# A change to a kernel

A Trainium2 kernel in raw Bass. Each change is traced through the code before it is run; then its result is given, and at the end why.

## The inputs

From the reference program:

~~~python
kernel_name = 'mk_vit_tower_d1_tok_img768_r4_dd4955'
~~~

The reference program's inputs, by name, type and shape:

~~~text
x: float32 [64, 3, 112, 112]
L0_tok_ln_gamma: float32 [3840]
L0_tok_ln_beta: float32 [3840]
L0_tok_W: float32 [3840, 192]
L0_tok_b: float32 [192]
L0_attn_w_attn: float32 [192, 576]
L0_attn_b_attn: float32 [576]
L0_attn_w_proj: float32 [192, 192]
L0_attn_b_proj: float32 [192]
L0_ffn_Ws: float32 [192, 8]
L0_ffn_bs: float32 [8]
L0_ffn_W1: float32 [8, 192, 768]
L0_ffn_b1: float32 [8, 768]
L0_ffn_W2: float32 [8, 768, 192]
L0_ffn_b2: float32 [8, 192]
~~~

## The kernel

This version passes the check below. Parts that the changes do not touch are left out, as marked.

~~~python
from collections import namedtuple
from contextlib import ExitStack
import concourse.bass as bass
from concourse import mybir
from concourse.alu_op_type import AluOpType as ALU
F32 = mybir.dt.float32
BF16 = mybir.dt.bfloat16
I32 = mybir.dt.int32
U32 = mybir.dt.uint32
ACT = mybir.ActivationFunctionType
AX = mybir.AxisListType.X
IMAGES, CH, SIDE, PATCH = 64, 3, 112, 16
GRID = SIDE // PATCH
SEQ = GRID * GRID
TOKENS = IMAGES * SEQ
DIM = 192
HALF = DIM // 2
HEADS, DH = 12, 16
HEAD_PAIRS = HEADS // 2
GROUPS = (slice(0, 4), slice(4, HEADS))
SMALL, LARGE = 4 * DH, 8 * DH
EXPERTS, FFN = 8, 768
SHIFTS = 5
PATCH_DIM = PATCH * PATCH * SHIFTS * CH
LN_EPS = 1e-5
# ... lines 26 to 32 stand in the diff
MULTIPLICITIES = (5, 4, 3, 1)
TILE = 128
TILES = (TOKENS + EXPERTS * (TILE - 1)) // TILE
FT = FFN // 128
FH = FT // 2
ROW = 2 * DIM
VALUES = 5
INDEX, PROB = slice(0, 2), slice(2, 5)
SKIP = 8192
Step = namedtuple("Step", "n half par quad ring")
def window():
# ... lines 44 to 51 left out
    for m in MULTIPLICITIES:
# ... lines 53 to 55 left out
        rows = -(-len(mine) // CHUNKS)
        multiplicity += [m] * rows
        base += rows
    return place, multiplicity
WINDOW, MULTIPLICITY = window()
KROWS = len(MULTIPLICITY)
_at = 0
def _columns(n):
    global _at
    _at += n
    return slice(_at - n, _at)
# ... lines 67 to 69 left out
C_HEADS = (_columns(4), _columns(8))
# ... lines 71 to 79 left out
C_WIDTH = _at
def at_least(eng, sem, value):
    if not isinstance(value, int) or value > 0:
        eng.wait_ge(sem, value)
def fixed_steps(i, count):
    def at(k):
        n = i + k
        return Step(n, n // 2, n % 2, n // 4, n % 4) if 0 <= n < count else None
    return at
def moving_steps(j, u):
    def at(k):
        c = 5 + u + k
        return Step(j * 4 + c, j * 2 + c // 2, c % 2, j + c // 4, c % 4)
    return at
def blocks_loop(eng, body):
    trips = (BLOCKS - 8) // 4
    for i in range(-3, 5):
        body(fixed_steps(i, BLOCKS))
# ... lines 98 to 100 left out
    for i in range(5 + 4 * trips, BLOCKS - 1):
        body(fixed_steps(i, BLOCKS))
def pairs_loop(eng, body, block_body, blocks_first=False):
    for i in range(-1, 5):
        steps = [(body, fixed_steps(i, PAIRS))]
        if 0 <= i < 4:
            steps.insert(0 if blocks_first else 1, (block_body, fixed_steps(BLOCKS - 1 + i, BLOCKS)))
        for step, at in steps:
            step(at)
# ... lines 110 to 122 left out
def build(nc, consts, xcol, wtok, gamma, beta, tok_b, wqkv, wproj, wrouter, w1, w2, b2, out):
    assert PAIRS % 4 == 0 and TILES % 4 == 0
    with ExitStack() as ctx:
        def sb(name, shape, dt=F32):
            return ctx.enter_context(nc.sbuf_tensor(name, shape, dt))
        def bank(name):
            return ctx.enter_context(nc.psum_tensor(name, [128, 512], F32))
# ... lines 130 to 134 left out
        cst = sb("cst", [128, C_WIDTH])
        ident = cst[:, C_IDENT]
# ... lines 137 to 143 left out
        wqkv_sb = sb("wqkv_sb", [HALF + 1, 2, 3 * DIM])
        wproj_sb = sb("wproj_sb", [HALF + 1, 2, DIM])
        wrouter_sb = sb("wrouter_sb", [HALF + 1, 2, EXPERTS])
# ... lines 147 to 153 left out
        sqr = [sb(f"sqr{i}", [KROWS, 128]) for i in range(2)]
        c0_half = sb("c0_half", [128, DIM])
        tok_st = sb("tok_st", [128, 2])
        tok_m2 = sb("tok_m2", [128, 1])
        tok_var = sb("tok_var", [128, 1])
        tok_rs = sb("tok_rs", [128, 1])
        hb = [sb(f"hb{i}", [128, DIM]) for i in range(2)]
        bn1, mv1, ve1, rs1 = (sb(n, [128, k]) for n, k in (("bn1", 6), ("mv1", 2), ("ve1", 1), ("rs1", 1)))
        bn2, mv2, ve2, rs2 = (sb(n, [128, k]) for n, k in (("bn2", 6), ("mv2", 2), ("ve2", 1), ("rs2", 1)))
        xn = [sb(f"xn{i}", [128, DIM]) for i in range(2)]
# ... lines 164 to 171 stand in the diff
        ss = sb("ss", [128, HEADS, SEQ])
# ... lines 173 to 189 stand in the diff
        r_den = sb("r_den", [128, PAIRS])
        r_prob = sb("r_prob", [128, PAIRS])
        r_eq = sb("r_eq", [128, PAIRS, EXPERTS])
        r_w = sb("r_w", [128, PAIRS, EXPERTS])
        r_wm = sb("r_wm", [128, PAIRS])
        r_ohb = sb("r_ohb", [128, PAIRS, EXPERTS], BF16)
        before_b = sb("before_b", [128, 128], BF16)
        valid_b = sb("valid_b", [128, 128], BF16)
        iota_b = sb("iota_b", [128, 128], BF16)
        one1 = sb("one1", [128, EXPERTS * PAIRS])
# ... lines 200 to 233 left out
        w1s = [x_mem[0:HALF + 1, 2 * i:2 * i + 2].rearrange("k a f -> k (a f)")[:, 0:2 * FFN]
               .rearrange("k (a f) -> k a f", a=2) for i in range(2)]
        g = [sb(f"g{i}", [128, ROW]) for i in range(4)]
        gT = sb("gT", [HALF + 1, 2, 128])
# ... lines 238 to 252 left out
        xp_done = sem("xp_done")
        sq_done, sqr_done, tok_mm = sem("sq_done"), sem("sqr_done"), sem("tok_mm")
        st_done, m2_done, var_done, tok_rstd, hb_done = (
            sem("st_done"), sem("m2_done"), sem("var_done"), sem("tok_rstd"), sem("hb_done"))
        bn1_done, mv1_done, ve1_done, rs1_done, xn_done = (
            sem("bn1_done"), sem("mv1_done"), sem("ve1_done"), sem("rs1_done"), sem("xn_done"))
        t1_mm, xnT_done, qk_mm, v_mm, qk_sb, km_done, v_sb = (
            sem("t1_mm"), sem("xnT_done"), sem("qk_mm"), sem("v_mm"), sem("qk_sb"), sem("km_done"), sem("v_sb"))
        s_mm, smax, ssub, p_done, pt_mm, pt_sb = (
            sem("s_mm"), sem("smax"), sem("ssub"), sem("p_done"), sem("pt_mm"), sem("pt_sb"))
        pv_mm, rden_done, o_done, t2_mm, oT_done, pj_mm = (
            sem("pv_mm"), sem("rden_done"), sem("o_done"), sem("t2_mm"), sem("oT_done"), sem("pj_mm"))
# ... lines 265 to 267 left out
        t3_mm, x2T_done, lg_mm, lg_done = sem("t3_mm"), sem("x2T_done"), sem("lg_mm"), sem("lg_done")
# ... lines 269 to 271 left out
        index_ready, index_placed = sem("index_ready"), sem("index_placed")
        prob_ready, prob_placed, prob_read = sem("prob_ready"), sem("prob_placed"), sem("prob_read")
        eid_done, idx_done = sem("eid_done"), sem("idx_done")
        w1_in = [sem(f"w1_in{i}") for i in range(2)]
        g_in = [sem(f"g_in{i}") for i in range(4)]
        gt_mm, gT_done, up_mm, gelu_done, down_mm = (
            sem("gt_mm"), sem("gT_done"), sem("up_mm"), sem("gelu_done"), sem("down_mm"))
        yb_done, res_done = sem("yb_done"), sem("res_done")
        g_at_done, s_at_done = sem("g_at_done"), sem("s_at_done")
        res_out = [sem(f"res_out{i}") for i in range(2)]
# ... lines 282 to 287 stand in the diff
            for n in range(0, PAIRS, 8):
                for v in range(values.start, values.stop):
                    ins = eng.tensor_tensor(tile_v[:, n:n + 8, v, :], tile_oh[:, n:n + 8, :],
                                            vals[:, n:n + 8, v].unsqueeze(2).to_broadcast([128, 8, TILES]), ALU.mult)
                ins.then_inc(ready, 1)
        block = ctx.enter_context(nc.Block())
        @block.sync
        def _(sp):
            for c in range(CHUNKS):
                sp.dma_start(wt_in[:, c], wtok[:, c]).then_inc(wt_in_sem[c], 16)
            def load_x(b):
                at_least(sp, tok_mm, b.n - 3)
                at_least(sp, sq_done, b.n - 3)
                src = xcol[bass.ds(b.n, 1)].rearrange("a k c t -> (a k) c t")
                sp.dma_start(xt[b.ring][:], src).then_inc(x_in[b.ring], 16)
            def store_embedding(b):
                sp.wait_ge(hb_done, b.n + 1)
                rows = LAST_ROWS if isinstance(b.n, int) and b.n == BLOCKS - 1 else 128
                sp.dma_start(h0_dram[bass.ds(b.n * 128, rows), :], hb[b.par][0:rows, :]).then_inc(hb_out[b.par], 16)
# ... lines 307 to 312 left out
            def load_second_layer(p):
                if isinstance(p.n, int) and p.n == 0:
                    sp.wait_ge(c0_half_mm, 1)
                    sp.wait_ge(centred, CHUNKS)
                    sp.dma_start(b2_sb[:], b2.unsqueeze(0).to_broadcast([128, EXPERTS, DIM])).then_inc(w2_in, 16)
                width = EXPERTS * FT * DIM // PAIRS
                part = bass.ds(p.n * width, width)
                sp.dma_start(w2_sb[:].rearrange("k e f d -> k (e f d)")[:, part],
                             w2.rearrange("k e f d -> k (e f d)")[:, part]).then_inc(w2_in, 16)
            def load_embedding(p):
                if isinstance(p.n, int) and p.n == 0:
                    for i in range(2):
                        sp.wait_ge(hb_out[i], 16 * ((BLOCKS + 1 - i) // 2))
                at_least(sp, h1_done, p.n - 3)
                for a in range(2):
                    sp.dma_start(h0[p.ring][a * SLOT:a * SLOT + SEQ, :],
                                 h0_dram[bass.ds(p.n * PAIR_TOKENS + a * SEQ, SEQ), :]).then_inc(h0_in[p.ring], 16)
            def store_rows(p):
                sp.wait_ge(xn2_done, p.n + 1)
                for a in range(2):
                    sp.dma_start(rows_dram[bass.ds(p.n * PAIR_TOKENS + a * SEQ, SEQ), :],
                                 row[p.par][a * SLOT:a * SLOT + SEQ, :]).then_inc(row_out[p.par], 16)
            def body(pair):
                if p := pair(-1):
                    load_embedding(p)
                if p := pair(0):
                    load_second_layer(p)
                if p := pair(-3):
# ... lines 341 to 343 left out
            def tile_body(tile):
                if t := tile(2):
                    at_least(sp, up_mm, 2 * (t.n - 1))
                    e = sp.value_load(eid[0:1, bass.ds(t.n, 1)], min_val=0, max_val=EXPERTS - 1)
                    sp.dma_start(w1s[t.par][:], w1[bass.ds(e, 1)].rearrange("e k c f -> (e k) c f"))\
# ... lines 349 to 354 left out
        def _(pe):
            def sum_beta(first):
                for s in range(SHIFTS):
                    for i in range(2):
                        c = first + i
                        if s == 0:
                            pe.wait_ge(wt_in_sem[c], 16)
                        mm = pe.matmul(c0_ps[i * 64:(i + 1) * 64, 0:DIM],
                                       bet[:, c, s:s + 1].to_broadcast([KROWS, 64]), wt_in[:, c, s, :],
                                       start=(first == 0 and s == 0), stop=(first == CHUNKS - 2 and s == SHIFTS - 1))
                return mm
# ... lines 366 to 368 left out
            for c in range(CHUNKS):
                if c % 2 == 0 and c + 2 < CHUNKS:
                    last = sum_beta(c + 2)
                    if c + 4 == CHUNKS:
                        last.then_inc(c0_half_mm, 1)
                pe.wait_ge(weff_step, 2 * (SHIFTS - 1) * (c // 2 + 1) - 1 + c % 2)
                mm = pe.matmul(c1_ps[:, 0:DIM], ones[0:KROWS, :], weff[:, c, 0:DIM],
                               start=(c == 0), stop=(c == CHUNKS - 1))
            mm.then_inc(c1_mm, 1)
            def fold_beta():
                pe.wait_ge(c0_half_sb, 1)
                pe.wait_ge(consts_in, 16)
                pe.matmul(c0_ps[:, 256:256 + DIM], cst[:, C_PICK].to_broadcast([128, 128]), c0_half[:, :],
                          start=True, stop=False)
                pe.matmul(c0_ps[:, 256:256 + DIM], ones[0:1, :], tokb[:, :], start=False, stop=True).then_inc(c0_mm, 1)
            def tokens(b):
                pe.wait_ge(x_in[b.ring], 16 * (b.quad + 1))
                at_least(pe, hb_done, b.n - 3)
                y = y_ps[b.ring]
                for c in range(CHUNKS):
                    if isinstance(b.n, int) and b.n == 0:
                        pe.wait_ge(centred, c + 1)
                    pe.matmul(y[:, 0:DIM + 1], xt[b.ring][:, c, :], weff[:, c, :],
                              start=(c == 0), stop=(c == CHUNKS - 1))
                pe.wait_ge(sqr_done, b.n + 1)
                pe.matmul(y[:, DIM + 1:DIM + 2], sqr[b.par][:, :], cst[0:KROWS, C_MEAN],
                          start=True, stop=True).then_inc(tok_mm, 1)
            def turn(src, dst, n, ready, done):
                pe.wait_ge(ready, n + 1)
                for k in range(2):
                    mm = pe.transpose(dst[0:HALF, k * 128:(k + 1) * 128],
                                      src[:, k * HALF:(k + 1) * HALF], ident)
                mm.then_inc(done, 1)
            def block_body(block):
                if b := block(0):
                    tokens(b)
                    if isinstance(b.n, int) and b.n == 0:
                        fold_beta()
                if b := block(-3):
# ... lines 408 to 444 stand in the diff
                pe.wait_ge(km_done, p.n + 1)
                for gr in range(2):
                    at_least(pe, pt_sb, 2 * p.n - 1 + gr)
# ... lines 448 to 457 stand in the diff
            def turn_probs(p, gr):
                pe.wait_ge(p_done, 2 * p.n + 1 + gr)
                for i in range(heads_of(gr) // 2):
                    h = GROUPS[gr].start + 2 * i
                    mm = pe.transpose(s_ps[gr][:, i * 128:(i + 1) * 128],
                                      pr[:, h:h + 2, :].rearrange("p h t -> p (h t)"), ident)
# ... lines 464 to 476 stand in the diff
                at_least(pe, h1_done, p.n)
                for k in range(2):
                    kr = HALF + 1 - k
                    mm = pe.matmul(pj_ps, oT[0:kr, k, :], wproj_sb[0:kr, k, :],
                                   start=(k == 0), stop=(k == 1))
                mm.then_inc(pj_mm, 1)
            def router(p):
                pe.wait_ge(x2T_done, p.n + 1)
# ... lines 485 to 495 stand in the diff
                if p := pair(-1):
                    scores(p)
                if p := pair(-2):
                    if isinstance(p.n, int) and p.n == 0:
                        pe.wait_ge(hb_done, BLOCKS)
                    at_least(pe, oT_done, p.n)
                    turn(o, t2_ps, p.n, o_done, t2_mm)
                if p := pair(-3):
# ... lines 504 to 509 stand in the diff
                if p := pair(-1):
                    turn_probs(p, 0)
                if p := pair(-2):
                    project(p)
                if p := pair(-1):
                    turn_probs(p, 1)
                if p := pair(-3):
                    router(p)
                if p := pair(-1):
# ... lines 519 to 523 left out
            pe.matmul(s_ps[1][:, 0:PAIRS * EXPERTS], valid_b[:, :], flat, start=True, stop=True)\
                .then_inc(r_sb, 1)
            def place(values, dst, ready, done):
                for n in range(PAIRS):
                    if n % 8 == 0:
                        pe.wait_ge(slots_ready, n // 8 + 1)
                        pe.wait_ge(ready, n // 8 + 1)
                    mm = pe.matmul(dst[:, 0:TILES * (values.stop - values.start)], slot_oh[:, n, :],
                                   tile_v[:, n, values, :].rearrange("p v t -> p (v t)"),
                                   start=(n == 0), stop=(n == PAIRS - 1))
# ... lines 534 to 540 stand in the diff
                at_least(pe, gT_done, t.n)
                for k in range(2):
                    mm = pe.transpose(t3_ps[0:HALF, k * 128:(k + 1) * 128],
                                      g[t.ring][:, k * HALF:(k + 1) * HALF], ident)
                mm.then_inc(gt_mm, 1)
            def up(t):
                pe.wait_ge(gT_done, t.n + 1)
                if isinstance(t.n, int) and t.n == 1:
                    pe.wait_ge(prob_read, 1)
                pe.wait_ge(w1_in[t.par], 16 * (t.half + 1))
                for hb in range(2):
                    at_least(pe, gelu_done, 2 * (t.n - 2) + 1 + hb)
                    for i in range(FH):
                        f = hb * FH + i
                        for k in range(2):
                            kr = HALF + 1 - k
                            mm = pe.matmul(h_ps[t.par][hb][:, i * TILE:(i + 1) * TILE],
                                           w1s[t.par][0:kr, k, f * 128:(f + 1) * 128], gT[0:kr, k, :],
                                           start=(k == 0), stop=(k == 1))
                    mm.then_inc(up_mm, 1)
            def down(t):
                e = pe.value_load(eid[0:1, bass.ds(t.n, 1)], min_val=0, max_val=EXPERTS - 1)
                at_least(pe, yb_done, t.n - 1)
                for f in range(FT):
                    if f % FH == 0:
                        pe.wait_ge(gelu_done, 2 * t.n + 1 + f // FH)
                    mm = pe.matmul(out_ps[t.par][:, 0:DIM], hT[t.par][:, f, :],
                                   w2_sb[:, bass.ds(e, 1), f, :].rearrange("p e d -> p (e d)"),
                                   start=(f == 0), stop=(f == FT - 1))
                mm.then_inc(down_mm, 1)
            def tile_body(tile):
                if t := tile(0):
                    up(t)
                    if isinstance(t.n, int) and t.n == 0:
                        place(PROB, v_ps, prob_ready, prob_placed)
# ... lines 576 to 582 left out
        def _(act):
            act.dma_start(cst[:], consts).then_inc(consts_in, 16)
# ... lines 585 to 592 left out
            act.wait_ge(c0_half_mm, 1)
            act.copy(c0_half[:], c0_ps[:, 0:DIM]).then_inc(c0_half_sb, 1)
            act.dma_start(wqkv_sb[:], wqkv).then_inc(wq_in, 16)
            act.dma_start(wproj_sb[:], wproj).then_inc(wq_in, 16)
            act.dma_start(wrouter_sb[:], wrouter).then_inc(wq_in, 16)
            def square(b):
                act.wait_ge(x_in[b.ring], 16 * (b.quad + 1))
                at_least(act, sqr_done, b.n - 1)
                act.activation(sq[b.par][:], xt[b.ring][:], ACT.Square).then_inc(sq_done, 1)
            def copy_block(b):
# ... lines 603 to 613 stand in the diff
                act.copy(dst[0:HALF, :, :].rearrange("k a t -> k (a t)"), src[0:HALF, 0:256]).then_inc(done, 1)
            def exps(p, gr):
                act.wait_ge(ssub, 2 * p.n + 1 + gr)
                at_least(act, pt_mm, 2 * p.n - 1 + gr)
# ... lines 618 to 627 stand in the diff
                    act.wait_ge(pt_mm, 2 * p.n + 1 + gr)
                    first, pairs = GROUPS[gr].start // 2, heads_of(gr) // 2
                    act.copy(prT[:, first:first + pairs, :].rearrange("p h s -> p (h s)"),
                             s_ps[gr][:, 0:pairs * 128]).then_inc(pt_sb, 1)
            act.wait_ge(init_done, 1)
            def block_body(block):
                if b := block(2):
                    square(b)
                if b := block(-3):
# ... lines 637 to 643 stand in the diff
                if p := pair(-1):
                    exps(p, 0)
                if p := pair(-3):
                    copy_turned(x2T, t3_ps, t3_mm, lg_mm, p.n, x2T_done)
# ... lines 648 to 655 stand in the diff
            def gelus(t):
                h_ps = ((s0_ps, s1_ps), (qk_ps, v_ps))
                at_least(act, down_mm, t.n - 1)
                for hb in range(2):
                    act.wait_ge(up_mm, 2 * t.n + 1 + hb)
                    act.activation(hT[t.par][:, hb * FH:(hb + 1) * FH, :].rearrange("p f t -> p (f t)"),
                                   h_ps[t.par][hb][:, 0:FH * TILE], ACT.Gelu).then_inc(gelu_done, 1)
            def copy_rows(t):
                act.wait_ge(gt_mm, t.n + 1)
                at_least(act, up_mm, 2 * t.n)
                act.copy(gT[0:HALF, :, :].rearrange("k a t -> k (a t)"), t3_ps[0:HALF, 0:256]).then_inc(gT_done, 1)
            def tile_body(tile):
                if t := tile(0):
                    gelus(t)
                if t := tile(1):
                    copy_rows(t)
            tiles_loop(act, tile_body)
        @block.gpsimd
        def _(pool):
            for x in h0:
                x_zero = pool.memset(x[:], 0.0)
            x_zero.then_inc(h0_zero, 1)
# ... lines 678 to 692 stand in the diff
                pool.tensor_tensor(ve[:], mv[:, 1:2], cst[:, C_EPS], ALU.add).then_inc(ve_sem, 1)
                pool.wait_ge(ve_sem, n + 1)
                pool.tensor_tensor(rs[:], ve[:], cst[:, C_POWER], ALU.pow).then_inc(done, 1)
            def token_deviation(p):
                pool.wait_ge(st_done, p.n + 1)
                pool.tensor_tensor(tok_m2[:], tok_st[:, 0:1], tok_st[:, 0:1], ALU.mult).then_inc(m2_done, 1)
                pool.wait_ge(m2_done, p.n + 1)
                pool.tensor_tensor(tok_var[:], tok_st[:, 1:2], tok_m2[:], ALU.subtract).then_inc(var_done, 1)
                pool.wait_ge(var_done, p.n + 1)
                pool.tensor_tensor(tok_rs[:], tok_var[:], cst[:, C_POWER], ALU.pow).then_inc(tok_rstd, 1)
# ... lines 703 to 707 left out
            def body(pair):
                if p := pair(0):
                    mask_k(p)
                if p := pair(-2):
# ... lines 712 to 718 left out
            def gather(t):
                at_least(pool, res_done, t.n - 3)
                apart(pool)
                pool.tensor_copy(g_at[t.ring][:], gather_at[:, bass.ds(t.n, 1)]).then_inc(g_at_done, 1)
                pool.wait_ge(g_at_done, t.n + 1)
                apart(pool)
                pool.indirect_dma_start(g[t.ring][:, :], None, rows_dram[:, :],
                                        bass.IndirectOffsetOnAxis(ap=g_at[t.ring][:, 0:1], axis=0))\
                    .then_inc(g_in[t.ring], 16)
            def scatter(t):
                pool.wait_ge(res_done, t.n + 1)
                at_least(pool, res_out[t.par], t.half * 16)
                apart(pool)
                pool.tensor_copy(s_at[t.par][:], scatter_at[:, bass.ds(t.n, 1)]).then_inc(s_at_done, 1)
                pool.wait_ge(s_at_done, t.n + 1)
                apart(pool)
                pool.indirect_dma_start(out_rows, bass.IndirectOffsetOnAxis(ap=s_at[t.par][:, 0:1], axis=0),
# ... lines 736 to 745 left out
        def _(dve):
            dve.memset(ones[:], 1.0)
            dve.memset(one1[:], 1.0)
            for x in (*xp, oT, x2T, gT):
                dve.memset(x[HALF:HALF + 1, :, :], 1.0)
            dve.memset(pr[:, :, SEQ:SLOT], 0.0)
            dve.memset(r_prev[:, 0:1], 0.0)
            for v in vb:
                dve.memset(v[0:SLOT, :, :, DH + 1:2 * DH + 2], 0.0)
                dve.memset(v[SLOT:128, :, :, 0:DH + 1], 0.0)
                dve.memset(v[0:SLOT, :, :, DH:DH + 1], 1.0)
                last = dve.memset(v[SLOT:128, :, :, 2 * DH + 1:2 * DH + 2], 1.0)
            last.then_inc(init_done, 1)
            dve.wait_ge(gb_in, 16 * 3)
            step = 0
            for first in range(0, CHUNKS, 2):
                for s in range(1, SHIFTS):
                    for c in (first, first + 1):
# ... lines 764 to 767 left out
                        dve.scalar_tensor_tensor(out=weff[:, c, 0:DIM], in0=wt_in[:, c, s, :],
                                                 scalar=gam[:, c, s:s + 1], in1=weff[:, c, 0:DIM],
                                                 op0=ALU.mult, op1=ALU.add).then_inc(weff_step, 1)
                        step += 1
            dve.wait_ge(consts_in, 16)
            for c in range(CHUNKS):
                dve.tensor_copy(weff[:, c, DIM:DIM + 1], cst[0:KROWS, C_MEAN])
            dve.wait_ge(c1_mm, 1)
            dve.tensor_scalar(c1[:], c1_ps[:, 0:DIM], cst[:, C_MEAN], None, ALU.mult).then_inc(c1_sb, 1)
            dve.wait_ge(c1_sb, 1)
            for c in range(CHUNKS):
                dve.tensor_tensor(weff[:, c, 0:DIM], weff[:, c, 0:DIM], c1[0:KROWS, :], ALU.subtract)\
                    .then_inc(centred, 1)
            dve.tensor_copy(valid_b[:], cst[:, C_VALID].to_broadcast([128, 128]))
            dve.tensor_copy(before_b[:], cst[:, C_BEFORE])
# ... lines 783 to 802 stand in the diff
                dve.tensor_reduce(sqr[b.par][:, :], sq[b.par][:].rearrange("k c t -> k t c"), AX, ALU.add).then_inc(sqr_done, 1)
            def shift_scores(p):
                for gr in range(2):
                    heads = GROUPS[gr]
                    dve.wait_ge(s_mm, 2 * p.n + 1 + gr)
                    v = s_ps[gr][:, 0:heads_of(gr) * SEQ].rearrange("p (h t) -> p h t", t=SEQ)
                    dve.tensor_reduce(smx[:, heads], v, AX, ALU.max).then_inc(smax, 1)
                    dve.wait_ge(smax, 2 * p.n + 1 + gr)
                    at_least(dve, p_done, 2 * p.n - 1 + gr)
                    dve.tensor_tensor(ss[:, heads, :], v,
                                      smx[:, heads].unsqueeze(2).to_broadcast([128, heads_of(gr), SEQ]),
                                      ALU.subtract).then_inc(ssub, 1)
# ... lines 815 to 821 stand in the diff
                v = v_ps[:, 0:DIM].rearrange("p (a h d) -> p a h d", a=2, h=HEAD_PAIRS)
                dve.tensor_copy(vb[p.par][0:SLOT, :, :, 0:DH], v[0:SLOT])
                dve.tensor_copy(vb[p.par][SLOT:128, :, :, DH + 1:2 * DH + 1], v[SLOT:128])\
                    .then_inc(v_sb, 1)
            def statistics(p, src, bn, mv, src_done, bn_sem, mv_sem):
                dve.wait_ge(src_done, p.n + 1)
                dve.bn_stats(bn[:], src).then_inc(bn_sem, 1)
                dve.wait_ge(bn_sem, p.n + 1)
                apart(dve)
                dve.bn_aggr(mv[:], bn[:]).then_inc(mv_sem, 1)
            def add_residual(p):
                dve.wait_ge(pj_mm, p.n + 1)
                dve.wait_ge(h0_in[p.ring], 32 * (p.quad + 1))
                at_least(dve, row_out[p.par], p.half * 32)
                at_least(dve, t3_mm, p.n - 1)
                dve.tensor_tensor(row[p.par][:, DIM:ROW], pj_ps, h0[p.ring][:], ALU.add).then_inc(h1_done, 1)
                statistics(p, row[p.par][:, DIM:ROW], bn2, mv2, h1_done, bn2_done, mv2_done)
            def second_norm(p):
                dve.wait_ge(mv2_done, p.n + 1)
                dve.wait_ge(rs2_done, p.n + 1)
                dve.tensor_scalar(row[p.par][:, 0:DIM], row[p.par][:, DIM:ROW], mv2[:, 0:1], rs2[:, 0:1],
                                  ALU.subtract, ALU.mult).then_inc(xn2_done, 1)
            def token_statistics(b):
                dve.wait_ge(tok_mm, b.n + 1)
                y = y_ps[b.ring]
                dve.tensor_copy(tok_st[:, 0:1], y[:, DIM:DIM + 1])
                dve.tensor_scalar(tok_st[:, 1:2], y[:, DIM + 1:DIM + 2], LN_EPS, None, ALU.add).then_inc(st_done, 1)
            def embed(b):
                if isinstance(b.n, int) and b.n == 0:
                    dve.wait_ge(c0_mm, 1)
                    dve.tensor_copy(c0[:], c0_ps[:, 256:256 + DIM]).then_inc(c0_sb, 1)
                    dve.wait_ge(c0_sb, 1)
                dve.wait_ge(tok_rstd, b.n + 1)
                at_least(dve, hb_out[b.par], b.half * 16)
                dve.scalar_tensor_tensor(out=hb[b.par][:], in0=y_ps[b.ring][:, 0:DIM], scalar=tok_rs[:, 0:1], in1=c0[:],
                                         op0=ALU.mult, op1=ALU.add).then_inc(hb_done, 1)
                statistics(b, hb[b.par][:], bn1, mv1, hb_done, bn1_done, mv1_done)
            def first_norm(b):
                dve.wait_ge(mv1_done, b.n + 1)
                at_least(dve, t1_mm, b.n - 1)
                dve.wait_ge(rs1_done, b.n + 1)
                dve.tensor_scalar(xn[b.par][:], hb[b.par][:], mv1[:, 0:1], rs1[:, 0:1],
                                  ALU.subtract, ALU.mult).then_inc(xn_done, 1)
# ... lines 865 to 875 left out
            def body(pair):
                if p := pair(-2):
                    normalise_mix(p)
                if p := pair(-3):
                    second_norm(p)
                if p := pair(-1):
                    shift_scores(p)
                if p := pair(0):
                    copy_v(p)
                if p := pair(-2):
                    add_residual(p)
                if p := pair(-3):
# ... lines 888 to 890 left out
            def step_(ins):
                done[0] += 1
                ins.then_inc(r_step, 1)
                dve.wait_ge(r_step, done[0])
            def over_experts(x):
                return x.unsqueeze(2).to_broadcast([128, PAIRS, EXPERTS])
            dve.wait_ge(lg_done, PAIRS)
# ... lines 898 to 900 left out
            step_(dve.tensor_tensor(r_w[:], r_eq[:],
                                    cst[:, C_FIRST].unsqueeze(1).to_broadcast([128, PAIRS, EXPERTS]), ALU.mult))
# ... lines 903 to 905 left out
            dve.tensor_copy(vals[:, :, 0], cst[:, C_TOKEN].to_broadcast([128, PAIRS]))
            dve.tensor_copy(vals[:, :, 1], cst[:, C_PAIR])
# ... lines 908 to 911 left out
            step_(dve.tensor_tensor_scan(r_cum[:].rearrange("p e a -> p (e a)"), one1[:],
                                         r_tot[:].rearrange("p e a -> p (e a)"), 0.0, ALU.mult, ALU.add))
# ... lines 914 to 919 left out
            step_(dve.tensor_tensor_scan(r_end[:], one1[:, 0:EXPERTS], r_nt[:], 0.0, ALU.mult, ALU.add))
            step_(dve.tensor_tensor(r_ends[:], r_end[:].unsqueeze(1).to_broadcast([128, TILES, EXPERTS]),
                                    cst[:, C_IOTA][:, 0:TILES].unsqueeze(2).to_broadcast([128, TILES, EXPERTS]),
# ... lines 923 to 926 left out
            step_(dve.scalar_tensor_tensor(out=r_base[:], in0=r_start[:], scalar=float(TILE), in1=r_prev[:],
                                           op0=ALU.mult, op1=ALU.subtract))
            step_(dve.tensor_tensor(r_off2[:], r_cum[:], r_base[:].unsqueeze(2).to_broadcast([128, EXPERTS, PAIRS]),
                                    ALU.add))
            step_(dve.tensor_tensor(r_off3[:], before, r_off2[:].rearrange("p e a -> p a e"), ALU.add))
            step_(dve.tensor_tensor(r_pos4[:], r_off3[:], r_ohb[:], ALU.mult))
# ... lines 933 to 937 left out
            step_(dve.scalar_tensor_tensor(out=r_div[:], in0=r_divi[:], scalar=1.0,
                                           in1=cst[:, C_JUNK].to_broadcast([128, PAIRS]),
                                           op0=ALU.mult, op1=ALU.add))
            dve.tensor_tensor(tile_oh[:], r_div[:].unsqueeze(2).to_broadcast([128, PAIRS, TILES]),
                              iota_b[:, 0:TILES].unsqueeze(1).to_broadcast([128, PAIRS, TILES]), ALU.is_equal)\
                .then_inc(places_done, 1)
            for n in range(0, PAIRS, 8):
                dve.tensor_tensor(slot_oh[:, n:n + 8, :], r_mod[:, n:n + 8].unsqueeze(2).to_broadcast([128, 8, 128]),
                                  iota_b[:].unsqueeze(1).to_broadcast([128, 8, 128]), ALU.is_equal).then_inc(slots_ready, 1)
            dve.wait_ge(index_placed, 1)
            step_(dve.tensor_copy(got[:, INDEX], o_ps[:, 0:2 * TILES].rearrange("p (v t) -> p v t", v=2)))
            dve.tensor_scalar(g_empty[:], got[:, 0], 0.0, float(SKIP), ALU.is_equal, ALU.mult)
            step_(dve.scalar_tensor_tensor(out=g_idx[:], in0=got[:, 1], scalar=float(PAIR_TOKENS), in1=got[:, 0],
                                           op0=ALU.mult, op1=ALU.add))
# ... lines 952 to 956 left out
            step_(dve.reciprocal(r_prob[:], r_den[:]))
            step_(dve.tensor_copy(vals[:, :, 2], r_prob[:]))
            step_(dve.tensor_tensor(r_res[:], r_prob[:], vals[:, :, 2], ALU.subtract))
            step_(dve.tensor_copy(vals[:, :, 3], r_res[:]))
            step_(dve.tensor_tensor(r_res2[:], r_res[:], vals[:, :, 3], ALU.subtract))
            step_(dve.tensor_copy(vals[:, :, 4], r_res2[:]))
            tile_values(dve, PROB, prob_ready)
            dve.wait_ge(prob_placed, 1)
            dve.tensor_copy(got[:, PROB], v_ps[:, 0:3 * TILES].rearrange("p (v t) -> p v t", v=3)).then_inc(prob_read, 1)
# ... lines 966 to 972 stand in the diff
                    e = dve.value_load(eid[0:1, bass.ds(t.n, 1)], min_val=0, max_val=EXPERTS - 1)
                    dve.wait_ge(down_mm, t.n + 1)
                    at_least(dve, res_done, t.n)
                    dve.tensor_tensor(yb[:], out_ps[t.par][:, 0:DIM],
                                      b2_sb[:, bass.ds(e, 1), :].rearrange("p e d -> p (e d)"), ALU.add).then_inc(yb_done, 1)
                    dve.wait_ge(yb_done, t.n + 1)
                    at_least(dve, res_out[t.par], t.half * 16)
                    dve.scalar_tensor_tensor(out=res[t.par][:], in0=yb[:], scalar=prob[:, bass.ds(t.n, 1)],
                                             in1=g[t.ring][:, DIM:ROW], op0=ALU.mult, op1=ALU.add).then_inc(res_done, 1)
            tiles_loop(dve, tile_body)
def constants():
# ... lines 984 to 988 left out
    c[:, C_BEFORE] = np.where((p[:, None] >= p[None, :]) & (p % SLOT < SEQ)[:, None], -1, 0)
    c[:, C_HEADS[0]] = p[:, None] % SMALL // DH == np.arange(4)[None, :]
    c[:, C_HEADS[1]] = p[:, None] // DH == np.arange(8)[None, :]
# ... lines 992 to 994 left out
    c[:, C_VALID] = (p % SLOT < SEQ)[:, None]
    c[:, C_JUNK] = (p % SLOT >= SEQ)[:, None] * 64.0
    c[:, C_TOKEN] = (p // SLOT * SEQ + p % SLOT + 1)[:, None]
# ... lines 998 to 1001 left out
def lay_out(inputs):
# ... lines 1003 to 1008 left out
    tokens = np.zeros((KROWS, CHUNKS, BLOCKS * 128), f32)
# ... lines 1010 to 1012 left out
    xcol = tokens.reshape(KROWS, CHUNKS, BLOCKS, 128).transpose(2, 0, 1, 3)
# ... lines 1014 to 1025 left out
    def halves(weight, bias):
        m = np.zeros((HALF + 1, 2, weight.shape[1]), f32)
        m[:HALF] = weight.reshape(2, HALF, -1).transpose(1, 0, 2)
        m[HALF, 0] = bias
        return m
    def qkv_order(m):
        q, k, v = m[..., :DIM], m[..., DIM:2 * DIM], m[..., 2 * DIM:]
        v = v.reshape(v.shape[:-1] + (HEAD_PAIRS, 2, DH)).swapaxes(-3, -2).reshape(v.shape)
        return np.concatenate([q[..., SMALL:], k[..., SMALL:], q[..., :SMALL], k[..., :SMALL], v], axis=-1)
# ... lines 1035 to 1048 left out
def kernel(**inputs):
# ... lines 1050 to 1056 left out
    out = nc.dram_tensor("out", (IMAGES, SEQ, DIM), F32, kind="ExternalOutput").ap()
# ... lines 1058 to 1060 left out
~~~

## The check

Each version is built for the chip and then run in the instruction-level simulator with its race detector on. The run must end, and the outputs must be finite and agree with the reference within bounds. A version can fail by a data race, a semaphore race, a deadlock, NaN or inf, wrong values, a read of memory that it has not written, or a refusal by the build. The simulator fills memory that was never written with NaN and refuses most reads of bytes that still belong to an earlier tile. The race detector takes semaphore waits and drains, with what follows from them, as order. Queue order serves between TensorE's matmuls and transposes, except in the row-tile case below; on another engine it does not order a compute instruction's write after an earlier compute instruction's read, whatever the distance. It also counts as data races, when nothing orders them, two engines on one PSUM bank and 32-partition quadrant, reads included; two matmuls from different row tiles of one tiling mode into one bank and quadrant; and two Pool instructions in which different Q7 cores both read or both write the same 16 partitions, the cores being counted from each operand's start partition. A wait on an engine's compute instruction covers its earlier compute instructions. Most reads of SBUF or PSUM bytes last written under another tensor's name are refused, padding included.

## Change 1, to the kernel above

~~~diff
--- before.py
+++ after.py
@@ -26,7 +26,8 @@
 PAIRS = IMAGES // 2
 SLOT = 64
 PAIR_TOKENS = 2 * SEQ
-SPAN = SEQ + SLOT
+DUO_TOKENS = 2 * PAIR_TOKENS
+SPAN = 3 * SEQ + SLOT
 BLOCKS = -(-TOKENS // 128)
 LAST_ROWS = TOKENS - (BLOCKS - 1) * 128
 CHUNKS = 8
@@ -164,8 +165,8 @@
         xnT = sb("xnT", [HALF, 2, BLOCKS * 128])
         xp = [sb(f"xp{i}", [HALF + 1, 2, SPAN]) for i in range(2)]
         h0 = [sb(f"h0_{i}", [128, DIM]) for i in range(4)]
-        qk = [sb(f"qk{i}", [128, 2 * PAIR_TOKENS + 2 * SEQ]) for i in range(2)]
-        q_small, k_small = 2 * PAIR_TOKENS, 2 * PAIR_TOKENS + SEQ
+        qk_large = [sb(f"qk_large{i}", [128, 2 * DUO_TOKENS]) for i in range(2)]
+        qk_small = [sb(f"qk_small{i}", [128, 2 * PAIR_TOKENS]) for i in range(2)]
         km_small = sb("km_small", [128, 4, SEQ])
         km_large = sb("km_large", [128, 2, 8, SEQ])
         vb = [sb(f"vb{i}", [128, 2, HEAD_PAIRS, 2 * (DH + 1)]) for i in range(2)]
@@ -173,17 +174,18 @@
         smx = sb("smx", [128, HEADS])
         pr = sb("pr", [128, HEADS, SLOT])
         prT = sb("prT", [128, HEAD_PAIRS, 128])
-        rden = sb("rden", [128, HEADS])
+        rden = sb("rden", [128, HEAD_PAIRS, 2])
         o = sb("o", [128, DIM])
         oT = sb("oT", [HALF + 1, 2, 128])
         row = [sb(f"row{i}", [128, ROW]) for i in range(2)]
         x2T = sb("x2T", [HALF + 1, 2, 128])
         logits = sb("logits", [128, PAIRS, EXPERTS])
-        qk_ps, v_ps, s0_ps, s1_ps, o_ps, t2_ps, t3_ps, lg_ps = (
-            bank(n) for n in ("qk_ps", "v_ps", "s0_ps", "s1_ps", "o_ps", "t2_ps", "t3_ps", "lg_ps"))
+        qk_ps, qs_ps, v_ps, s0_ps, s1_ps, o_ps, t2_ps, t3_ps = (
+            bank(n) for n in ("qk_ps", "qs_ps", "v_ps", "s0_ps", "s1_ps", "o_ps", "t2_ps", "t3_ps"))
+        lg_ps = t3_ps[:, 256:256 + EXPERTS]
         s_ps = (s0_ps, s1_ps)
         pj_ps = t2_ps[:, 256:256 + DIM]
-        y_ps, t1_ps, c1_ps, c0_ps = (t2_ps, o_ps, v_ps, lg_ps), t3_ps, s0_ps, s1_ps
+        y_ps, t1_ps, c1_ps, c0_ps = (t2_ps, qs_ps, v_ps, o_ps), t3_ps, s0_ps, s1_ps
         r_mx = sb("r_mx", [128, PAIRS])
         r_sh = sb("r_sh", [128, PAIRS, EXPERTS])
         r_ex = sb("r_ex", [128, PAIRS, EXPERTS])
@@ -282,6 +284,8 @@
         waited = [sem("waited_dve"), sem("waited_pool")]
         def apart(eng):
             eng.sem_inc(waited[0 if eng is nc.vector else 1], 1)
+        def first(p, a):
+            return p.par * PAIR_TOKENS + a * SEQ
         def heads_of(gr):
             return GROUPS[gr].stop - GROUPS[gr].start
         def tile_values(eng, values, ready):
@@ -408,37 +412,41 @@
                     at_least(pe, xnT_done, b.n)
                     if isinstance(b.n, int) and b.n == BLOCKS - 1:
                         pe.wait_ge(x2T_done, 1)
+                        pe.wait_ge(lg_done, 1)
                     turn(xn[b.par], t1_ps, b.n, xn_done, t1_mm)
             blocks_loop(pe, block_body)
             def project_qk(p):
-                pe.wait_ge(xp_done, p.n + 1)
-                at_least(pe, qk_sb, p.n)
+                pe.wait_ge(xp_done, p.half + 1)
+                if isinstance(p.n, int) and p.n == 0:
+                    pe.wait_ge(hb_done, BLOCKS - 3)
+                at_least(pe, qk_sb, p.half)
+                x = xp[p.ring // 2]
                 for m in range(2):
                     for k in range(2):
                         kr = HALF + 1 - k
-                        pe.matmul(qk_ps[:, m * PAIR_TOKENS:(m + 1) * PAIR_TOKENS],
-                                  wqkv_sb[0:kr, k, m * LARGE:(m + 1) * LARGE], xp[p.par][0:kr, k, 0:PAIR_TOKENS],
+                        pe.matmul(qk_ps[:, m * DUO_TOKENS:(m + 1) * DUO_TOKENS],
+                                  wqkv_sb[0:kr, k, m * LARGE:(m + 1) * LARGE], x[0:kr, k, 0:DUO_TOKENS],
                                   start=(k == 0), stop=(k == 1))
                 for m in range(2):
                     for k in range(2):
                         kr = HALF + 1 - k
+                        w = 2 * LARGE + m * SMALL
                         for a in range(2):
-                            w = 2 * LARGE + m * SMALL
-                            mm = pe.matmul(qk_ps[a * SLOT:(a + 1) * SLOT, q_small + m * SEQ:q_small + (m + 1) * SEQ],
-                                           wqkv_sb[0:kr, k, w:w + SMALL], xp[p.par][0:kr, k, a * SEQ:(a + 1) * SEQ],
-                                           start=(k == 0), stop=(k == 1))
+                            tokens_a = x[0:kr, k, 0:DUO_TOKENS].rearrange("k (j a t) -> k a j t", j=2, a=2)[:, a]
+                            mm = pe.matmul(qs_ps[a * SLOT:(a + 1) * SLOT, m * PAIR_TOKENS:(m + 1) * PAIR_TOKENS],
+                                           wqkv_sb[0:kr, k, w:w + SMALL], tokens_a, start=(k == 0), stop=(k == 1))
                 mm.then_inc(qk_mm, 1)
             def project_v(p):
                 if isinstance(p.n, int) and p.n == 0:
                     pe.wait_ge(hb_done, BLOCKS - 2)
                 at_least(pe, v_sb, p.n)
-                for a in range(2):
-                    for k in range(2):
-                        kr = HALF + 1 - k
-                        for odd in range(2):
-                            w = 2 * DIM + odd * HALF
+                for odd in range(2):
+                    w = slice(2 * DIM + odd * HALF, 2 * DIM + (odd + 1) * HALF)
+                    for a in range(2):
+                        for k in range(2):
+                            kr = HALF + 1 - k
                             mm = pe.matmul(v_ps[odd * SLOT:(odd + 1) * SLOT, a * HALF:(a + 1) * HALF],
-                                           xp[p.par][0:kr, k, a * SEQ:a * SEQ + SLOT], wqkv_sb[0:kr, k, w:w + HALF],
+                                           xp[p.ring // 2][0:kr, k, first(p, a):first(p, a) + SLOT], wqkv_sb[0:kr, k, w],
                                            start=(k == 0), stop=(k == 1))
                 mm.then_inc(v_mm, 1)
             def scores(p):
@@ -448,10 +456,10 @@
                     for a in range(2):
                         rows = slice(a * SLOT, (a + 1) * SLOT)
                         if gr == 0:
-                            q = qk[p.par][rows, q_small:q_small + SLOT]
+                            q = qk_small[p.ring // 2][rows, p.par * SEQ:p.par * SEQ + SLOT]
                             k = km_small[rows].rearrange("k h t -> k (h t)")
                         else:
-                            q = qk[p.par][:, a * SEQ:a * SEQ + SLOT]
+                            q = qk_large[p.ring // 2][:, first(p, a):first(p, a) + SLOT]
                             k = km_large[:, a].rearrange("k h t -> k (h t)")
                         mm = pe.matmul(s_ps[gr][rows, 0:heads_of(gr) * SEQ], q, k, start=True, stop=True)
                     mm.then_inc(s_mm, 1)
@@ -464,13 +472,17 @@
                 mm.then_inc(pt_mm, 1)
             def mix(p):
                 pe.wait_ge(v_sb, p.n + 1)
+                if isinstance(p.n, int) and p.n == 0:
+                    pe.wait_ge(hb_done, BLOCKS - 1)
                 at_least(pe, o_done, p.n)
                 for hp in range(HEAD_PAIRS):
                     for gr in range(2):
                         if 2 * hp == GROUPS[gr].start:
                             pe.wait_ge(pt_sb, 2 * p.n + 1 + gr)
-                    mm = pe.matmul(o_ps[:, hp * 68:(hp + 1) * 68], prT[:, hp, :], vb[p.par][:, :, hp, :],
-                                   start=True, stop=True)
+                    for a in range(2):
+                        mm = pe.matmul(o_ps[a * SLOT:(a + 1) * SLOT, hp * 34:(hp + 1) * 34],
+                                       prT[:, hp, a * SLOT:(a + 1) * SLOT], vb[p.par][:, a, hp, :],
+                                       start=True, stop=True)
                 mm.then_inc(pv_mm, 1)
             def project(p):
                 pe.wait_ge(oT_done, p.n + 1)
@@ -485,11 +497,11 @@
                 at_least(pe, lg_done, p.n)
                 for k in range(2):
                     kr = HALF + 1 - k
-                    mm = pe.matmul(lg_ps[:, 0:EXPERTS], x2T[0:kr, k, :], wrouter_sb[0:kr, k, :],
+                    mm = pe.matmul(lg_ps, x2T[0:kr, k, :], wrouter_sb[0:kr, k, :],
                                    start=(k == 0), stop=(k == 1))
                 mm.then_inc(lg_mm, 1)
             def body(pair):
-                if p := pair(0):
+                if (p := pair(0)) and p.par == 0:
                     if isinstance(p.n, int) and p.n == 0:
                         pe.wait_ge(wq_in, 16 * 3)
                     project_qk(p)
@@ -504,6 +516,7 @@
                     if isinstance(p.n, int) and p.n < 2:
                         pe.wait_ge(xnT_done, BLOCKS - 1 + p.n)
                     at_least(pe, x2T_done, p.n)
+                    at_least(pe, lg_done, p.n)
                     turn(row[p.par], t3_ps, p.n, xn2_done, t3_mm)
                 if p := pair(0):
                     project_v(p)
@@ -534,7 +547,7 @@
                 mm.then_inc(done, 1)
             place(INDEX, o_ps, index_ready, index_placed)
             h_ps = ((s0_ps, s1_ps), (qk_ps, v_ps))
-            out_ps = (lg_ps, t2_ps)
+            out_ps = (qs_ps, t2_ps)
             pe.wait_ge(w2_in, 16 * (PAIRS + 1))
             def turn_rows(t):
                 pe.wait_ge(g_in[t.ring], 16 * (t.quad + 1))
@@ -603,11 +616,12 @@
                 act.wait_ge(t1_mm, b.n + 1)
                 act.copy(xnT[:, :, bass.ds(b.n * 128, 128)],
                          t1_ps[0:HALF, 0:256].rearrange("k (a t) -> k a t", a=2)).then_inc(xnT_done, 1)
-            def copy_pair(p):
+            def copy_duo(p):
                 act.wait_ge(xnT_done, min(BLOCKS, (p.n * PAIR_TOKENS + SPAN - 1) // 128 + 1)
                             if isinstance(p.n, int) else BLOCKS)
-                at_least(act, v_mm, p.n - 1)
-                act.copy(xp[p.par][0:HALF, :, :], xnT[:, :, bass.ds(p.n * PAIR_TOKENS, SPAN)]).then_inc(xp_done, 1)
+                at_least(act, v_mm, p.n - 2)
+                act.copy(xp[p.ring // 2][0:HALF, :, :],
+                         xnT[:, :, bass.ds(p.n * PAIR_TOKENS, SPAN)]).then_inc(xp_done, 1)
             def copy_turned(dst, src, ready, used, n, done):
                 act.wait_ge(ready, n + 1)
                 at_least(act, used, n)
@@ -618,10 +632,11 @@
                 act.activation(pr[:, GROUPS[gr], 0:SEQ], ss[:, GROUPS[gr], :], ACT.Exp,
                                scale=float(DH) ** -0.5).then_inc(p_done, 1)
             def copy_qk(p):
-                act.wait_ge(qk_mm, p.n + 1)
-                at_least(act, s_mm, 2 * p.n - 2)
-                at_least(act, km_done, p.n - 1)
-                act.copy(qk[p.par][:], qk_ps[:, 0:2 * PAIR_TOKENS + 2 * SEQ]).then_inc(qk_sb, 1)
+                act.wait_ge(qk_mm, p.half + 1)
+                at_least(act, s_mm, 2 * (p.n - 2))
+                at_least(act, km_done, p.n - 2)
+                act.copy(qk_small[p.ring // 2][:], qs_ps[:, 0:2 * PAIR_TOKENS])
+                act.copy(qk_large[p.ring // 2][:], qk_ps[:, 0:2 * DUO_TOKENS]).then_inc(qk_sb, 1)
             def copy_probs(p):
                 at_least(act, pv_mm, p.n)
                 for gr in range(2):
@@ -637,7 +652,7 @@
                     copy_block(b)
             blocks_loop(act, block_body)
             def body(pair):
-                if p := pair(0):
+                if (p := pair(0)) and p.par == 0:
                     copy_qk(p)
                 if p := pair(-2):
                     copy_turned(oT, t2_ps, t2_mm, pj_mm, p.n, oT_done)
@@ -648,8 +663,8 @@
                 if p := pair(-1):
                     exps(p, 1)
                     copy_probs(p)
-                if p := pair(1):
-                    copy_pair(p)
+                if (p := pair(1)) and p.par == 0:
+                    copy_duo(p)
             pairs_loop(act, body, block_body)
             act.wait_ge(r_exp, 1)
             act.activation(r_ex[:], r_sh[:], ACT.Exp).then_inc(r_exp, 1)
@@ -678,15 +693,17 @@
             pool.wait_ge(init_done, 1)
             pool.wait_ge(consts_in, 16)
             def mask_k(p):
-                pool.wait_ge(qk_sb, p.n + 1)
+                pool.wait_ge(qk_sb, p.half + 1)
                 at_least(pool, s_mm, 2 * p.n)
-                def mask(dst, gr, at):
-                    k = qk[p.par][:, at:at + SEQ].unsqueeze(1).to_broadcast([128, heads_of(gr), SEQ])
-                    return pool.tensor_tensor(dst, k, cst[:, C_HEADS[gr]].unsqueeze(2)
+                def mask(dst, gr, k):
+                    return pool.tensor_tensor(dst, k.unsqueeze(1).to_broadcast([128, heads_of(gr), SEQ]),
+                                              cst[:, C_HEADS[gr]].unsqueeze(2)
                                               .to_broadcast([128, heads_of(gr), SEQ]), ALU.mult)
-                mask(km_small[:], 0, k_small)
+                at = PAIR_TOKENS + p.par * SEQ
+                mask(km_small[:], 0, qk_small[p.ring // 2][:, at:at + SEQ])
                 for a in range(2):
-                    last = mask(km_large[:, a], 1, PAIR_TOKENS + a * SEQ)
+                    at = DUO_TOKENS + first(p, a)
+                    last = mask(km_large[:, a], 1, qk_large[p.ring // 2][:, at:at + SEQ])
                 last.then_inc(km_done, 1)
             def inverse_deviation(mv, ve, rs, n, ready, ve_sem, done):
                 pool.wait_ge(ready, n + 1)
@@ -783,20 +800,13 @@
             dve.tensor_copy(iota_b[:], cst[:, C_IOTA])
             def normalise_mix(p):
                 dve.wait_ge(pv_mm, p.n + 1)
-                v = o_ps[:, 0:HEAD_PAIRS * 68].rearrange("p (h a o d) -> p a h o d", h=HEAD_PAIRS, a=2, o=2)
-                for a in range(2):
-                    rows = slice(a * SLOT, (a + 1) * SLOT)
-                    ins = dve.reciprocal(rden[rows, :].rearrange("p (h o) -> p h o", o=2), v[rows, a, :, :, DH])
-                ins.then_inc(rden_done, 1)
+                v = o_ps[:, 0:HEADS * (DH + 1)].rearrange("p (h d) -> p h d", h=HEADS)
+                dve.reciprocal(rden[:].rearrange("p a b -> p (a b)"), v[:, :, DH]).then_inc(rden_done, 1)
                 dve.wait_ge(rden_done, p.n + 1)
                 at_least(dve, t2_mm, p.n)
-                for a in range(2):
-                    rows = slice(a * SLOT, (a + 1) * SLOT)
-                    ins = dve.tensor_tensor(o[rows, :].rearrange("p (h o d) -> p h o d", h=HEAD_PAIRS, o=2),
-                                            v[rows, a, :, :, 0:DH],
-                                            rden[rows, :].rearrange("p (h o) -> p h o", o=2).unsqueeze(3)
-                                            .to_broadcast([SLOT, HEAD_PAIRS, 2, DH]), ALU.mult)
-                ins.then_inc(o_done, 1)
+                dve.tensor_tensor(o[:].rearrange("p (h d) -> p h d", h=HEADS), v[:, :, 0:DH],
+                                  rden[:].rearrange("p a b -> p (a b)").unsqueeze(2).to_broadcast([128, HEADS, DH]),
+                                  ALU.mult).then_inc(o_done, 1)
             def sum_squares(b):
                 dve.wait_ge(sq_done, b.n + 1)
                 at_least(dve, tok_mm, b.n - 1)
@@ -815,7 +825,7 @@
             def copy_logits(p):
                 dve.wait_ge(lg_mm, p.n + 1)
                 dve.tensor_copy(logits[:, bass.ds(p.n, 1), :].rearrange("p a e -> p (a e)"),
-                                lg_ps[:, 0:EXPERTS]).then_inc(lg_done, 1)
+                                lg_ps).then_inc(lg_done, 1)
             def copy_v(p):
                 dve.wait_ge(v_mm, p.n + 1)
                 at_least(dve, pv_mm, p.n - 1)
@@ -966,7 +976,7 @@
             dve.wait_ge(prob_read, 1)
             step_(dve.tensor_tensor(g_p12[:], got[:, 2], got[:, 3], ALU.add))
             step_(dve.tensor_tensor(prob[:], g_p12[:], got[:, 4], ALU.add))
-            out_ps = (lg_ps, t2_ps)
+            out_ps = (qs_ps, t2_ps)
             dve.wait_ge(w2_in, 16 * (PAIRS + 1))
             def tile_body(tile):
                 if t := tile(-1):
~~~

### Trace

1. Hunks in order.
- Constants: `DUO_TOKENS`=196; `SPAN` 113 → 3·49+64=211.
- SBUF: `xp` [97,2,211]; `qk` becomes `qk_large` [128,392] and `qk_small` [128,196]; `rden` [128,6,2].
- PSUM: `qs_ps` takes the eighth bank; `lg_ps` = `t3_ps[:, 256:264]`; `y_ps` = (t2, qs, v, o).
- New helper `first(p, a)`.
- PE last block waits `lg_done` ≥ 1.
- `project_qk` runs on even pairs, counts by `half`, small heads go to `qs_ps`.
- `project_v`: loop order odd, a, k; `xp[ring//2]`.
- `scores` reads the new q slices.
- `mix`: two column-tile matmuls per head pair; waits `hb_done` ≥ 24.
- `router`, t3 turn: `lg_ps` view, wait on `lg_done`.
- `out_ps[0]` = `qs_ps` on PE and DVE.
- ACT `copy_duo`, `copy_qk` (two copies), even pairs only.
- Pool `mask_k` slices.
- DVE `normalise_mix`, `copy_logits`.

2. Constants. TOKENS=3136, BLOCKS=25, PAIRS=32, eight banks. `copy_duo` at n=30 reads `xnT` columns 2940..3150, inside 3200. At n=0 it waits for block count 210//128+1=2. SBUF growth per partition: `xp` 2·2·98·4=1568 bytes; `qk` 2·294·4 → 2·588·4, 2352 more. The total cannot be formed. `p.par` and `p.ring` are Python ints in `moving_steps` (c%2, c%4), so `p.par == 0` and `p.ring // 2` are static; half = 2j + c//2 = n//2.

3. Is `first` shadowed? `sum_beta(first)`, `copy_probs` and the DVE function bind `first` locally. PE's visible `_` assigns no `first`, so `project_v` and `scores` reach the helper, as does Pool's `mask_k`. `copy_v` does not call it.

4. Accumulation groups in `qs_ps`. Order for each m: (k0,a0,start), (k0,a1,start), (k1,a0), (k1,a1). a0 writes partitions 0..63, a1 64..127. The Trainium skill, "PSUM — Partial Sum Buffer", states that the first matmul clears bits only on the quadrants it writes, so the two groups are independent; m=1 starts after m=0 is finished. `project_v` now closes each group before the next opens. `router` clears t3's bits, where only transposes otherwise write. All operands start at row 0, so no second row tile enters `qs_ps`, `v_ps` or `o_ps`.

5. Values. `tokens_a` orders columns (j,t) for image a, so `qs_ps` holds q at j·49+t and k at 98+j·49+t, all 196 columns on 128 partitions. `scores` q reads par·49..+64 (max 113); `mask_k` reads 98+par·49 (max 196). Large q reads `first`..+64, max 211 of 392; k reads 196+`first`, max 392. `project_v` reads up to 147+64=211=SPAN. `mix` takes `prT` columns a·64.. as output partitions with `vb[:, a, hp, :]`, giving 34 columns per hp: (odd, 17), head index 2hp+odd, which matches `(h d)` with h=12, d=17. Junk rows have exp(0)=1 in their sum, so the reciprocal stays finite.

6. Duo counters. `copy_duo(n)` overwrites `xp[ring//2]`, last read by pairs n−4, n−3; `v_mm` ≥ n−2 covers `project_v(n−3)` and the earlier `project_qk(n−4)`. For n=4: `v_mm` ≥ 2. `project_v` of an odd pair follows the `xp_done` wait made by `project_qk` earlier on PE. `copy_qk(4)` waits `s_mm` ≥ 4 (scores of pair 1) and `km_done` ≥ 2 (mask of pair 1): the last readers of buffer 0. `qk_sb` sits on the second copy and covers the first. `project_qk(n)` waits `qk_sb` ≥ half before rewriting both banks. `copy_duo(n)` runs in trip n−1, `project_v(n−3)` in trip n−3: no cycle.

7. `qs_ps` as `y_ps[1]`. Blocks 1,…,21 use it; `embed(21)` raises `hb_done` to 22 = BLOCKS−3, the new wait. With a PE offset of 0 in `blocks_loop` ending at i=23, `tokens(21)` precedes `project_qk(0)`. `tokens(24)` (ring 0, `t2_ps`) runs at pair trip 0, guarded as before. `o_ps` last serves block 23; `mix(0)` waits `hb_done` ≥ 24. `v_ps` serves block 22; wait 23. `hb_done` ≥ 22 at trip 0 needs `embed(21)`, which depends on `tokens(21)` and Pool; the DVE block offsets are left out (lines 865 to 875).

8. `qs_ps` as `out_ps[0]`. Last ACT read is `copy_qk(30)`; PE's `scores(30)` waits `km_done`, which follows `qk_sb` ≥ 16. The first `down` comes later on PE, so it is ordered.

9. Bank t3 now has three users: PE, ACT (`copy_turned` x2T, `copy_block`), DVE (`copy_logits`). In steady state: turn(n) waits `x2T_done` ≥ n and `lg_done` ≥ n; ACT copy(n) waits `t3_mm` ≥ n+1; `router(n)` waits `x2T_done` ≥ n+1; `copy_logits(n)` waits `lg_mm` ≥ n+1; turn(n+1) waits `lg_done` ≥ n+1. The chain is serial. DVE `second_norm(n+1)` comes a trip after `copy_logits(n)` if line 888 holds it at pair(−3); that line is left out.

10. Interleaving with the last block turns on t3. In `pairs_loop`, trip i carries block step 24+i, and block(−3) gives turns of blocks 21, 22, 23, 24 at trips 0, 1, 2, 3. Pair turn(0) falls in trip 3, waiting `xnT_done` ≥ 24; turn(1) in trip 4, waiting ≥ 25. Block 24's turn waits `x2T_done` ≥ 1, which pair 0's turn in trip 3 must precede, so PE has body first. PE order in trip 3: turn(pair 0), `router(0)`, turn(block 24).
- `router(0)` writes t3 after `x2T_done` ≥ 1; ACT's `copy_block(23)` finished before turn(0) through `xnT_done` ≥ 24.
- `copy_logits(0)` against turn(block 24): closed by `pe.wait_ge(lg_done, 1)`.
- `copy_block(24)` waits `t1_mm` ≥ 25, after that turn, hence after `copy_logits(0)`.
- turn(1), `router(1)` and `copy_logits(1)` follow `xnT_done` ≥ 25.

11. Does the new `lg_done` ≥ 1 wait deadlock? DVE trip 3 needs `pv_mm` ≥ 2 (mix(1), trip 2), `s_mm` for pair 2, `v_mm` ≥ 4, `pj_mm` ≥ 2, `lg_mm` ≥ 1, the last four issued in PE's body of trip 3 before the block turn. A DVE block step placed first could hold `first_norm(24)`, needing `t1_mm` ≥ 23, met at trip 1. PE body needs ACT `pt_sb` for pair 2 and `x2T_done` 1; `copy_block(24)` cannot precede these on ACT, since the existing `x2T_done` wait already requires that. No cycle appears.

12. t3 in the expert phase. `turn_rows(0)` writes t3 with `at_least(pe, gT_done, 0)` empty. Is it ordered after `copy_logits(31)`, a new reader of this bank? `place(INDEX…)` waits `slots_ready`, raised by DVE after `dve.wait_ge(lg_done, PAIRS)`, and precedes `turn_rows`. That wait orders it.

13. Copy timing on ACT trip 0. `copy_duo(0)` at trip −1 needs `xnT_done` ≥ 2; `copy_duo(4)` at trip 3 needs (392+210)//128+1=5; from the moving steps on it needs 25, raised by `copy_block(24)` in trip 3. `copy_duo(6)` at trip 5 finds it met.

14. Weighing. No fault follows from the printed lines. The riskiest new access is DVE's read of `lg_ps` inside t3 beside the last block turn, closed by `pe.wait_ge(lg_done, 1)` and `at_least(pe, lg_done, p.n)`. Residual doubt lies in the SBUF total and the strided `tokens_a` operand. The forecast is a pass.

Verdict before the run: it passes the check (chance of passing: 77 in 100).

### Result

The version passed the check.

## Why change 1 passed

A near version failed with a data race:

~~~text
PsumBankConflict: PSUM bank conflict (core 0): PE WRITE(t3_ps) and the earlier DVE READ(t3_ps) both use PSUM bank 7, partitions 0-31, and nothing orders them: the earlier instruction is DVE instruction #277 and engine PE is only synchronized with DVE instructions through #271.
Prior Instruction I-4463 : DVE TensorCopy wait:S[lg_mm]>=1 out=[dt.float32@logits_set:[[256, 128], [1, 8]]] in=[dt.float32@t3_ps_set+256:[[512, 128], [1, 8]]]  update:S[lg_done]++1
[cut]
~~~

From that version to this one:

~~~diff
--- before.py
+++ after.py
@@ -413,4 +413,5 @@
                     if isinstance(b.n, int) and b.n == BLOCKS - 1:
                         pe.wait_ge(x2T_done, 1)
+                        pe.wait_ge(lg_done, 1)
                     turn(xn[b.par], t1_ps, b.n, xn_done, t1_mm)
             blocks_loop(pe, block_body)
~~~

The change moves the router logits into the transpose bank with `lg_ps = t3_ps[:, 256:256 + EXPERTS]`, so DVE's `copy_logits` becomes a new reader of `t3_ps`. In the kernel before the change, `lg_ps` lay in a bank apart from `t3_ps`, and PE's writes to `t3_ps` needed ordering against ACT only.

The deciding rule comes from the check and agrees with the Trainium skill, "PSUM — Partial Sum Buffer": two engines on one bank and quadrant collide even on disjoint columns. Here the transposes write columns 0 to 255 and DVE reads columns 256 to 263.

Pair turns are closed by `at_least(pe, lg_done, p.n)`. The weak place is the turn of block 24, where `t1_ps` is `t3_ps` and the turn follows pair 0's copy. `pe.wait_ge(x2T_done, 1)` orders it after ACT's copy, not after DVE's read. `pe.wait_ge(lg_done, 1)` closes that.

The near version lacks this one line. Its message names I-4463, a DVE copy waiting on `lg_mm>=1`, reading `t3_ps_set+256` and raising `lg_done`: that is `copy_logits(0)`. The PE write is not named in the part shown, but the one line that differs stands right before block 24's transposes, and the next PE writes to `t3_ps`, those of pair 1's turn, wait for `lg_done` themselves, so it is block 24's turn. Behaviour on the chip: not run.

The trace in hindsight. The forecast was right. Step 10 decided it: it placed block 24's turn after `router(0)` and closed it against `copy_logits(0)` with `pe.wait_ge(lg_done, 1)`, the line the near version lacks.

Step 1 is false in "`qs_ps` takes the eighth bank": `qs_ps` is named second, `t3_ps` last, and the message puts `t3_ps` in bank 7. Nothing rested on it.

Steps 7, 9 and 11 rested on left-out DVE lines (block offsets, the place of `copy_logits`). Step 10 inferred PE's body-first order, and step 11 guessed the trip of `mix(1)`.

The pass settles, for the build and simulator, the SBUF total, the strided `tokens_a` operand and the absence of deadlock.

To carry over. When a PSUM result is moved into spare columns of a bank already in use, list every other engine's access to that bank, reads included, under all its aliases, including prologue and overlap trips, and check that each is ordered against the new reader by waits or drains, with what follows from them.
